# A change to a kernel

A Trainium2 kernel in raw Bass. Each change is traced through the code before it is run; then its result is given, and at the end why.

## The inputs

From the reference program:

~~~python
kernel_name = 'mk_xattn_ffn_d2_seqx_r8_d050d2'
~~~

The reference program's inputs, by name, type and shape:

~~~text
x: float32 [16, 128, 128]
ctx_1024: float32 [16, 128, 128]
fside_BxSx4_0: float32 [16, 128, 4]
L0_xattn_Wq: float32 [1024, 128]
L0_xattn_bq: float32 [1024]
L0_xattn_Wk: float32 [1024, 128]
L0_xattn_bk: float32 [1024]
L0_xattn_Wv: float32 [1024, 128]
L0_xattn_bv: float32 [1024]
L0_xattn_Wo: float32 [128, 1024]
L0_xattn_bo: float32 [128]
L0_xattn_Wg: float32 [16, 8]
L0_xattn_bg: float32 [16]
L0_ffn_w1: float32 [512, 128]
L0_ffn_b1: float32 [512]
L0_ffn_w2: float32 [128, 512]
L0_ffn_b2: float32 [128]
L1_xattn_igate_kernel: float32 [384, 8]
L1_xattn_igate_bias: float32 [8]
L1_xattn_fgate_kernel: float32 [384, 8]
L1_xattn_fgate_bias: float32 [8]
L1_ffn_router_w: float32 [128, 16]
L1_ffn_gate_w: float32 [16, 128, 64]
L1_ffn_up_w: float32 [16, 128, 64]
L1_ffn_down_w: float32 [16, 64, 128]
L1_ffn_shared_gate_w: float32 [128, 128]
L1_ffn_shared_up_w: float32 [128, 128]
L1_ffn_shared_down_w: float32 [128, 128]
~~~

## The kernel

This version passes the check below. Parts that the changes do not touch are left out, as marked.

~~~python
from contextlib import ExitStack
import math
import concourse.bass as bass
from concourse import mybir
F32 = mybir.dt.float32
BF16 = mybir.dt.bfloat16
F16 = mybir.dt.float16
# ... lines 8 to 14 stand in the diff
DK = 64
HD = H0 * DK
CH = HD // P
# ... lines 18 to 25 left out
H1 = 8
HW1 = P // H1
GH1 = H1 // 2
STACK = 3 * HW1
# ... lines 30 to 35 left out
ROUND = 1.5 * 2.0 ** 23
# ... lines 37 to 40 left out
W_UP = 64.0
# ... lines 42 to 44 left out
def after(eng, sem, value):
    if isinstance(value, int) and value <= 0:
        return
    eng.wait_ge(sem, value)
class Order:
    def __init__(self, sem):
        self.eng, self.sem, self.n = None, sem, 0
    def on(self, eng):
        self.eng = eng
        return self
    def add(self, ins):
        self.n += 1
        ins.then_inc(self.sem, 1)
    def sync(self):
        self.eng.wait_ge(self.sem, self.n)
    def then(self, ins):
        self.add(ins)
        self.sync()
# ... lines 63 to 73 left out
def build(nc, T, out, stage):
    ctx = ExitStack()
    with ctx:
        def sb(name, shape, dt=F32, where=ctx):
            return where.enter_context(nc.sbuf_tensor(name, shape, dt))
        x_sb = sb("x_sb", [P, B, P])
        ctx_sb = sb("ctx_sb", [P, B, P])
        ctxT2 = sb("ctxT2", [P, 2, B, P], F16)
        ident = sb("ident", [P, P])
        identb = sb("identb", [P, P], BF16)
        bnst = sb("bnst", [P, B, 6])
        mv = sb("mv", [P, B, 2])
        rstd = sb("rstd", [P, B])
        steps = dict(dve=Order(ctx.enter_context(nc.semaphore("dve_order"))),
                     pool=Order(ctx.enter_context(nc.semaphore("pool_order"))),
                     asked=ctx.enter_context(nc.semaphore("sqrt_asked")),
                     shift=sb("ln_shift", [P, B]),
                     shift_ready=ctx.enter_context(nc.semaphore("ln_shift_ready")),
                     dve_xn=ctx.enter_context(nc.semaphore("dve_xn")),
                     act_xn=ctx.enter_context(nc.semaphore("act_xn")),
                     given=ctx.enter_context(nc.semaphore("sqrt_given")),
                     spent=[])
        later = dict(
# ... lines 97 to 103 left out
            q2=sb("q2", [P, FC, P], BF16),
            moe_w=sb("moe_w", [P, 3, NC, P]),
            rw=sb("rw", [P, E1]),
# ... lines 107 to 112 stand in the diff
            moe_lo=ctx.enter_context(nc.semaphore("moe_lo")),
            q_ready=ctx.enter_context(nc.semaphore("ffn_q_ready")),
        )
        for_attention = ExitStack()
        with for_attention:
            attention_phases(nc, T, sb, for_attention, x_sb, ctx_sb, ctxT2, ident, identb, bnst, mv, rstd,
                             later, steps)
        with ExitStack() as for_mlstm:
            ahead = dict(
                kS=sb("kS", [P, GH1, B, P], F16, for_mlstm),
                rowW=sb("rowW", [P, B // 4, H1, P], BF16, for_mlstm),
                rowX=sb("rowX", [P, B // 4, H1, P], BF16, for_mlstm),
                kS_in=for_mlstm.enter_context(nc.semaphore("ml_kS_in")),
                rows_set=for_mlstm.enter_context(nc.semaphore("ml_rows_set")),
# ... lines 127 to 133 stand in the diff
                                ahead)
        if stage >= 4:
            with ExitStack() as scope:
                moe_phase(nc, sb, scope, x_sb, ident, identb, bnst, mv, rstd, steps, later, out)
        else:
            s_out = ctx.enter_context(nc.semaphore("s_out"))
            with nc.Block() as block:
                @block.sync
                def _(sp):
                    sp.dma_start(out.rearrange("b s d -> s b d"), x_sb[:]).then_inc(s_out, 16)
                    sp.wait_ge(s_out, 16)
def attention_phases(nc, T, sb, scope, x_sb, ctx_sb, ctxT2, ident, identb, bnst, mv, rstd, later, steps):
# ... lines 146 to 169 left out
def prepare_phase(nc, T, sb, scope, x_sb, ctx_sb, ctxT2, ident, identb, bnst, mv, rstd, steps,
                  xT2, wT2, woT, kron2, spin, spun, biasT, bo_row, beta, alpha, gamma, least2,
                  arg, turns, whole, wave, emb2, vx2):
    def sem(name):
        steps["spent"].append(nc.alloc_semaphore(name=name))
        return steps["spent"][-1]
    raw = sb("raw", [P, 4, CH, P], F32, scope)
    xn = sb("xn", [P, B, P], F32, scope)
    box = sb("box", [P, B, 4], F32, scope)
    place = sb("place", [P, B, 4], F32, scope)
# ... lines 180 to 221 left out
        sem(n) for n in ("x_in", "ctx_in", "wo_in", "box_in", "wgh_in", "bias_in"))
    w_in = [sem(f"w{k}_in") for k in range(3)]
    ident_ready, ones_ready, delta_ready = sem("ident_ready"), sem("ones_ready"), sem("delta_ready")
    lnshift_ready, xn_dve, xn_act, xn_pool = (
        sem(n) for n in ("lnshift_ready", "xn_dve", "xn_act", "xn_pool"))
    boxes_ready, repeat_ready, kinds_ready, beta_psum, beta_ready, picked_psum, picked_read, sizes_ready = (
        sem(n) for n in ("boxes_ready", "repeat_ready", "kinds_ready", "beta_psum", "beta_ready", "picked_psum", "picked_read", "sizes_ready"))
    tr_psum, hi_ready, lo_ready, wo_ready = sem("tr_psum"), sem("hi_ready"), sem("lo_ready"), sem("wo_ready")
    dist_ready, square_ready, clip_ready, log_ready, frac_ready, wave_ready, emb_hi, bias_psum, biasT_ready, bo_psum = (
        sem(n) for n in ("dist_ready", "square_ready", "clip_ready", "log_ready", "frac_ready", "wave_ready",
                         "emb_hi", "bias_psum", "biasT_ready", "bo_psum"))
    phase_ready, sizes_psum, angle_ready, rounds_ready, spin_ready, spin_floor, spin_hi_ready, spin2_ready = (
        sem(n) for n in ("phase_ready", "sizes_psum", "angle_ready", "rounds_ready", "spin_ready", "spin_floor",
                         "spin_hi_ready", "spin2_ready"))
    wider_ready, wider_psum, mix_read, mix2_ready, mixer_ready, spun_psum, spun_hi_ready, spun_ready, wgp_ready = (
        sem(n) for n in ("wider_ready", "wider_psum", "mix_read", "mix2_ready", "mixer_ready", "spun_psum",
                         "spun_hi_ready", "spun_ready", "wgp_ready"))
    XN_ACT, XN_POOL = 1, 1
    XN_DVE = 4 - XN_ACT - XN_POOL
    def halves(n):
# ... lines 242 to 259 left out
    with nc.Block() as block:
        @block.sync
        def _(sp):
            sp.dma_start(box[:], T["fside_BxSx4_0"].rearrange("b s c -> s b c")).then_inc(box_in, 16)
            sp.dma_start(x_sb[:], T["x"].rearrange("b s d -> s b d")).then_inc(x_in, 16)
            sp.dma_start(ctx_sb[:], T["ctx_1024"].rearrange("b s d -> s b d")).then_inc(ctx_in, 16)
            for k, name in enumerate(("L0_xattn_Wq", "L0_xattn_Wk", "L0_xattn_Wv")):
                sp.dma_start(raw[:, k], T[name].rearrange("(c p) d -> p c d", p=P)).then_inc(w_in[k], 16)
            sp.dma_start(raw[:, 3], T["L0_xattn_Wo"].rearrange("p (c d) -> p c d", d=P)).then_inc(wo_in, 16)
        @block.scalar
        def _(act):
            act.dma_start(wgh[:, 0:8], T["L0_xattn_Wg"]).then_inc(wgh_in, 16)
            with nc.allow_non_contiguous_dma(reason="16 words of bg, once"):
                act.dma_start(wgh[:, 8:9], T["L0_xattn_bg"].rearrange("(h o) -> h o", o=1)).then_inc(wgh_in, 16)
# ... lines 274 to 290 left out
            def evacuate(n):
                act.wait_ge(tr_psum, n + 1)
                hi, _, up = halves(n)
                nc.scalar.activation(hi, psT[:, n % 3], ACT.Copy, scale=up).then_inc(hi_ready, 1)
            def evacuate_wo(n):
                act.wait_ge(tr_psum, n + 1)
                nc.scalar.activation(woT[:, 4 * n - 56:4 * n - 52], psT[:, n % 3], ACT.Copy,
                                     scale=1.0 / W_UP).then_inc(wo_ready, 1)
# ... lines 299 to 307 left out
            nc.scalar.activation(rstd[:], rstd[:], ACT.Sqrt).then_inc(steps["given"], 1)
# ... lines 309 to 318 left out
            for t in range(4):
                b = 4 * t + 3
                nc.scalar.activation(xn[:, b], x_sb[:, b], ACT.Identity, bias=lnshift[:, b:b + 1],
                                     scale=rstd[:, b:b + 1]).then_inc(xn_act, 1)
# ... lines 323 to 340 left out
        def _(pool):
# ... lines 342 to 355 left out
            pool.dma_start(bo_in[:], T["L0_xattn_bo"].rearrange("(o n) -> o n", o=1)
                           .to_broadcast([P, P])).then_inc(bias_in, 16)
# ... lines 358 to 382 left out
        def _(dve):
# ... lines 384 to 473 left out
            def low_half(n):
                dve.wait_ge(hi_ready, n + 1)
                hi, lo, up = halves(n)
# ... lines 477 to 616 left out
def attention_loop(nc, T, sb, scope, x_sb, ctxT2, identb, ident, bnst, mv, later, steps,
                   xT2, wT2, woT, kron2, spin, spun, biasT, bo_row, beta, alpha, gamma, least2,
                   arg, turns, whole, wave, emb2, vx2):
    def sem(name):
        return scope.enter_context(nc.semaphore(name))
# ... lines 622 to 630 left out
    def bank(name):
        return scope.enter_context(nc.psum_tensor(name, [P, HG, P], F32))
# ... lines 633 to 638 left out
        sem(n) for n in ("qp_psum", "q_ready", "kp_psum", "k_ready", "vp_psum", "vhi_ready", "v_ready"))
    max_psum, negmax_ready, score_psum, prob_ready, geo_psum, gprob_ready, gphi_ready, gplo_ready = (
        sem(n) for n in ("max_psum", "negmax_ready", "score_psum", "prob_ready", "geo_psum", "gprob_ready",
                         "gphi_ready", "gplo_ready"))
    pv_psum, rsum_ready, att_ready, attT_psum, attT_ready, op_psum, x1_ready, stat_ready = (
        sem(n) for n in ("pv_psum", "rsum_ready", "att_ready", "attT_psum", "attT_ready", "op_psum",
                         "x1_ready", "stat_ready"))
    dist_ready, square_ready, clip_ready, log_ready, turns_ready, whole_ready, frac_ready = (
        sem(n) for n in ("geo_dist_ready", "geo_square_ready", "geo_clip_ready", "geo_log_ready", "geo_turns_ready", "geo_whole_ready",
                         "geo_frac_ready"))
# ... lines 649 to 663 left out
    with nc.Block() as block:
# ... lines 665 to 710 left out
        def _(pe):
            mm_ = nc.tensor.matmul
# ... lines 713 to 857 left out
        def _(act):
# ... lines 859 to 898 left out
            def exponentials(b, u):
                act.wait_ge(score_psum, UN * b + u + 1)
                after(act, gprob_ready, UN * b + u - 1)
                nc.scalar.activation(prob[:, u % 2], psS[u % 2][:], ACT.Exp,
                                     scale=DK ** -0.5 / W_UP ** 2).then_inc(prob_ready, 1)
# ... lines 904 to 945 left out
        def _(dve):
            v = nc.vector
            def neg_max(b, u):
                dve.wait_ge(max_psum, UN * b + u + 1)
                after(dve, score_psum, UN * b + u - 1)
                v.tensor_reduce(negmax[:, u % 2], psM[u % 2][:], AX.X, ALU.max, negate=True).then_inc(negmax_ready, 1)
# ... lines 952 to 971 left out
            def v_lo(b, par, half):
                dve.wait_ge(vhi_ready, 2 * b + half + 1)
                v.tensor_tensor(vx2[:, par, 1, 8 * half:8 * half + 8, 0:DK],
                                aux[half][:].rearrange("p a m -> p (a m)").rearrange("p (h e) -> p h e", e=DK),
                                vx2[:, par, 0, 8 * half:8 * half + 8, 0:DK], ALU.subtract).then_inc(v_ready, 1)
            def residual(b):
                dve.wait_ge(op_psum, b + 1)
                dve.wait_ge(x_biased, 4)
                v.tensor_tensor(x_sb[:, b], x_sb[:, b], aux[0][:, 0], ALU.add).then_inc(x1_ready, 1)
                dve.wait_ge(x1_ready, b + 1)
                v.bn_stats(bnst[:, b], x_sb[:, b]).then_inc(stat_ready, 1)
                v.tensor_reduce(later["rowmax"][:, b], x_sb[:, b], AX.X, ALU.max).then_inc(max_ready, 1)
# ... lines 984 to 999 left out
            def fraction(g, par):
                dve.wait_ge(whole_ready, g - 1)
                dve.wait_ge(turns_ready, g - 1)
                v.scalar_tensor_tensor(out=flat(whole[:, par]), in0=flat(whole[:, par]), scalar=ROUND,
                                       in1=flat(turns[:, par]), op0=ALU.subtract,
                                       op1=ALU.subtract).then_inc(frac_ready, 1)
# ... lines 1006 to 1078 left out
def expert_halves(later):
    found = []
    for k in range(3):
        found.append((later["moe_w"][:, k].rearrange("p c d -> p (c d)"),
                      later["moe_w2"][:, k, 0].rearrange("p c d -> p (c d)"),
                      later["moe_w2"][:, k, 1].rearrange("p c d -> p (c d)")))
    found.append((later["rw"][:], later["rw2"][:, 0], later["rw2"][:, 1]))
    return found
# ... lines 1087 to 1089 left out
def layernorm_all(v, steps, count, order, dve, first, bnst, mv, rstd, eps=LN_EPS):
    aggregate(v, order, mv, bnst, range(first, B))
    order.sync()
    v.tensor_scalar(rstd[:], mv[:, :, 1], eps, None, ALU.add).then_inc(steps["asked"], 1)
    dve.wait_ge(steps["given"], count)
    order.then(v.reciprocal(rstd[:], rstd[:]))
    v.scalar_tensor_tensor(out=steps["shift"][:], in0=mv[:, :, 0], scalar=-1.0, in1=rstd[:], op0=ALU.mult,
                           op1=ALU.mult).then_inc(steps["shift_ready"], 1)
ACT_XN = 1
def dve_normalises(v, steps, t, xn, x_sb, mv, rstd):
    for b in range(4 * t, 4 * t + 4 - ACT_XN):
        v.tensor_scalar(xn[:, b], x_sb[:, b], mv[:, b, 0:1], rstd[:, b:b + 1],
                        ALU.subtract, ALU.mult).then_inc(steps["dve_xn"], 1)
def act_normalises(nc, act, steps, phase, xn, x_sb, rstd):
    act.wait_ge(steps["shift_ready"], phase)
    for b in range(B):
        if b % 4 >= 4 - ACT_XN:
            nc.scalar.activation(xn[:, b], x_sb[:, b], ACT.Identity, bias=steps["shift"][:, b:b + 1],
                                 scale=rstd[:, b:b + 1]).then_inc(steps["act_xn"], 1)
def wait_normalised(pe, steps, phase, t):
# ... lines 1110 to 1123 stand in the diff
    def sem(name):
        return scope.enter_context(nc.semaphore(name))
    q1, q2, b1, b2, ws, q_ready = (later[k] for k in ("q1", "q2", "b1", "b2", "ws", "q_ready"))
# ... lines 1127 to 1131 left out
    xn = sb("xn2", [P, B, P], F32, scope)
# ... lines 1133 to 1137 left out
    top = sb("top", [P, 2], F32, scope)
    topall = sb("topall", [P, 2], F32, scope)
# ... lines 1140 to 1142 left out
    round_ = sb("round_", [P, 1], F32, scope)
    psT = [scope.enter_context(nc.psum_tensor(f"psFT{i}", [P, TG, P], F32)) for i in range(2)]
    psW = scope.enter_context(nc.psum_tensor("psFW", [P, FC, 2 * P], BF16))
    psH = [scope.enter_context(nc.psum_tensor(f"psFH{i}", [P, TG * P], F32)) for i in range(2)]
# ... lines 1147 to 1154 stand in the diff
                         "ffn_sc1_ready"))
    hr_ready, hq_ready, y_psum, sc2_ready, row_psum, row_ready, y_done = (
        sem(n) for n in ("ffn_hr_ready", "ffn_hq_ready", "ffn_y_psum", "ffn_sc2_ready", "ffn_row_psum",
                         "ffn_row_ready", "ffn_y_done"))
# ... lines 1159 to 1186 stand in the diff
            nc.scalar.activation(rstd[:], rstd[:], ACT.Sqrt).then_inc(steps["given"], 1)
            act.wait_ge(qT_psum, 1)
            nc.scalar.copy(q1T[:], psW[:, :, 0:P]).then_inc(qT_ready, 1)
            act_normalises(nc, act, steps, 1, xn, x_sb, rstd)
            act.wait_ge(qT_psum, 2)
            nc.scalar.copy(q2T[:], psW[:, :, 0:P]).then_inc(qT_ready, 1)
            act.wait_ge(inv_ready, 1)
            for t in range(NT):
                act.wait_ge(xT_psum, t + 1)
                if t >= 2:
                    act.wait_ge(xq_ready, t - 1)
# ... lines 1198 to 1206 left out
            act.wait_ge(inv_ready, 2)
            for t in range(NT):
                for c in range(BY_ACT[t]):
                    nc.scalar.activation(hid[:, t, c], hid[:, t, c], ACT.Identity, bias=round_[:, 0:1],
                                         scale=inv[:, 1:2]).then_inc(hr_ready, 1)
            act.wait_ge(later["moe_in"], 16 * 7)
            for raw, hi, _ in expert_halves(later):
                nc.scalar.activation(hi, raw, ACT.Copy, scale=W_UP).then_inc(later["moe_hi"], 1)
        @block.vector
        def _(dve):
# ... lines 1217 to 1223 stand in the diff
                v.engine_nop().then_inc(inv_ready, 1)
            layernorm_all(v, steps, 2, order, dve, B - 1, bnst, mv, rstd)
            rowmax = later["rowmax"][:].rearrange("p b o -> p (b o)")
            order.then(v.tensor_tensor(rowmax, rowmax, mv[:, :, 0], ALU.subtract))
            order.then(v.tensor_tensor(rowmax, rowmax, rstd[:], ALU.mult))
            v.tensor_reduce(top[:, 0:1], rowmax, AX.X, ALU.max).then_inc(top_ready, 1)
            for t in range(NT):
                dve_normalises(v, steps, t, xn, x_sb, mv, rstd)
                if t == 0:
                    scales(0)
            def quant_bias(bias, sc, rc):
                order.then(v.reciprocal(rc, sc))
                order.then(v.tensor_tensor(bias, bias, rc, ALU.mult))
                order.then(v.tensor_scalar(bias, bias, ROUND, None, ALU.add))
                order.then(v.tensor_scalar(bias, bias, ROUND, None, ALU.subtract))
                order.then(v.tensor_tensor(bias, bias, sc, ALU.mult))
            for t in range(NT):
                dve.wait_ge(xf_ready, t + 1)
                order.then(v.tensor_scalar(xf[:, t % 2], xf[:, t % 2], 255.0, ROUND, ALU.min, ALU.add))
                v.tensor_scalar(xq[:, TG * t:TG * t + TG].rearrange("p b d -> p (b d)"), xf[:, t % 2], ROUND,
                                None, ALU.subtract).then_inc(xq_ready, 1)
# ... lines 1245 to 1248 left out
            for n in range(NT * FC):
                dve.wait_ge(hid_ready, n + 1)
                order.add(v.tensor_reduce(hmax[:, n:n + 1], hid[:, n // FC, n % FC], AX.X, ALU.max))
            order.sync()
            v.tensor_reduce(top[:, 1:2], hmax[:], AX.X, ALU.max).then_inc(top_ready, 1)
            scales(1)
            def rounded(t):
                for c in range(BY_ACT[t], FC):
                    order.add(v.tensor_scalar(hid[:, t, c], hid[:, t, c], inv[:, 1:2], ROUND, ALU.mult, ALU.add))
            def whole(t):
                order.sync()
                dve.wait_ge(hr_ready, sum(BY_ACT[:t + 1]))
                v.tensor_scalar(hq[:, t], hid[:, t], ROUND, 255.0, ALU.subtract, ALU.min).then_inc(hq_ready, 1)
            def scaled(t):
# ... lines 1263 to 1268 stand in the diff
                    order.add(v.bn_stats(bnst[:, b], x_sb[:, b]))
            rounded(0)
            order.then(v.tensor_scalar(sc2[:, 0:1], ws[:, FC:], step[:, 1:2], None, ALU.mult))
# ... lines 1272 to 1276 left out
            v.tensor_copy(row2[:], psR[:]).then_inc(row_ready, 1)
            rounded(1)
            whole(1)
            rounded(2)
            whole(2)
# ... lines 1282 to 1297 stand in the diff
                    pe.wait_ge(qT_ready, k)
# ... lines 1299 to 1304 stand in the diff
                    pe.wait_ge(xf_ready, t - 1)
                for j in range(TG):
                    mm = nc.tensor.transpose(psT[t % 2][:, j], xn[:, TG * t + j], ident[:])
                mm.then_inc(xT_psum, 1)
            pe.wait_ge(qT_ready, 2)
            for t in range(NT):
                pe.wait_ge(xq_ready, t + 1)
                for c in range(FC):
                    n = FC * t + c
                    if n >= 2:
# ... lines 1315 to 1320 stand in the diff
            mm.then_inc(row_psum, 1)
            for t in range(NT):
                pe.wait_ge(hq_ready, t + 1)
                if t >= 2:
                    pe.wait_ge(y_ready, t - 1)
                for j in range(TG):
                    for c in range(FC):
                        mm = mm_(psY[t % 2][:, j], hq[:, t, c, j * P:(j + 1) * P], q2T[:, c],
                                 start=(c == 0), stop=(c == FC - 1))
                mm.then_inc(y_psum, 1)
def mlstm_phase(nc, T, sb, scope, x_sb, ctx_sb, ctxT2, ident, identb, bnst, mv, rstd, steps, later, ahead):
    G = 2
    GH = H1 // G
    VW = HW1 + 1
    RING = 3
    PARTS = ((0, 0), (0, 1), (1, 0))
    def sem(name):
# ... lines 1338 to 1346 stand in the diff
    zeros = sb("zeros", [P, P], F32, scope)
    ones = sb("ones", [P, P], F32, scope)
    csum = sb("csum", [P, P], F32, scope)
# ... lines 1350 to 1355 left out
    eguard = sb("eguard", [P, B, H1], F32, scope)
    future = sb("future", [P, P], BF16, scope)
    qS = sb("qS", [P, GH, B, P], F16, scope)
    kS, rowW, rowX = ahead["kS"], ahead["rowW"], ahead["rowX"]
    v2 = sb("v2", [P, 2, B, H1, VW], F16, scope)
    decay = sb("decay", [P, G, GH, P], F32, scope)
    cmat = sb("cmat", [P, 2, G, GH, P], F32, scope)
    cmat2 = sb("cmat2", [P, 2, 2, G, GH, P], F16, scope)
    num = sb("num", [P, B, H1, VW], F32, scope)
    square = sb("square", [P, 2, H1, HW1], F32, scope)
    msq = sb("msq", [P, B, H1], F32, scope)
    factor = sb("factor", [P, B, H1], F32, scope)
    tmp = sb("tmp3", [P, B, H1], F32, scope)
    qS_in = sem("ml_qS_in")
    peak_in = [sem(f"ml_peak_in{k}") for k in range(4)]
    gain_in = [sem(f"ml_gain_in{k}") for k in range(4)]
    def place(b):
        return 4 * (b % 4) + b // 4
    def row_of(a, k, row):
        at = 32 * k + row
        return a[at:at + 1].rearrange("o b h q -> o (b h) q")
    with ExitStack() as prep, nc.Block() as block:
        psT = [prep.enter_context(nc.psum_tensor(f"psMT{i}", [P, 4, P], F32)) for i in range(2)]
# ... lines 1379 to 1385 stand in the diff
        abs_ready, soft_ready, gain_ready, guard_ready, guard_psum, eg_ready, vhi_ready = (
            sem(n) for n in ("ml_abs_ready", "ml_soft_ready", "ml_gain_ready", "ml_guard_ready",
# ... lines 1388 to 1401 stand in the diff
                for part in range(NSPLIT):
                    sp.dma_start(row_of(rowX, k, part), peak3[32 * k:32 * k + 32, part]).then_inc(peak_in[k], 16)
        @block.gpsimd
        def _(pool):
# ... lines 1406 to 1408 left out
            order.add(g.memset(v2[:, 0, :, :, HW1:], 1.0))
            order.add(g.memset(v2[:, 1, :, :, HW1:], 0.0))
            order.sync()
            order.add(g.affine_select(out=future[:], in_=future[:], compare_op=ALU.is_gt, fill=0.0,
                                      base=0, pattern=[[-1, P]], channel_multiplier=1))
# ... lines 1414 to 1419 stand in the diff
            order.then(g.tensor_copy(gain3[:, 1], gain_left[:]))
            order.then(g.tensor_tensor(gain_left[:], gain_left[:], gain3[:, 1], ALU.subtract))
            g.tensor_copy(gain3[:, 2], gain_left[:]).then_inc(gain_parts, 1)
            pool.wait_ge(gain_parts, 1)
            for k in range(4):
                for part in range(NSPLIT):
                    pool.dma_start(row_of(rowW, k, NSPLIT + part),
                                   gain3[32 * k:32 * k + 32, part]).then_inc(gain_in[k], 16)
        @block.scalar
        def _(act):
            act.wait_ge(steps["asked"], 3)
            nc.scalar.activation(rstd[:], rstd[:], ACT.Sqrt).then_inc(steps["given"], 1)
            nc.scalar.preload_act_table(ACT.Exp)
            act_normalises(nc, act, steps, 2, xn, x_sb, rstd)
            for t in range(4):
                act.wait_ge(qT_psum, t + 1)
                nc.scalar.copy(qT2[:, 0, 4 * t:4 * t + 4], psT[t % 2][:]).then_inc(qhi_ready, 1)
            nc.scalar.copy(v2[:, 0, :, :, 0:HW1],
                           ctx_sb[:].rearrange("p b (h e) -> p b h e", h=H1)).then_inc(vhi_ready, 1)
# ... lines 1439 to 1444 left out
            nc.scalar.activation(eguard[:].rearrange("p b h -> p (b h)"), psE[:], ACT.Exp,
                                 scale=-1.0).then_inc(eg_ready, 1)
        @block.vector
# ... lines 1448 to 1471 stand in the diff
                                       in1=gb[:, k].unsqueeze(1).to_broadcast([P, B, H1]), op0=ALU.mult,
                                       op1=ALU.add).then_inc(gates_ready, 1)
            dve.wait_ge(gatesT_psum, 1)
# ... lines 1475 to 1478 left out
            order.then(v.tensor_tensor(low[:], low[:], soft[:], ALU.subtract))
            order.then(v.tensor_tensor_scan(csum[:], ones[:], low[:], 0.0, ALU.mult, ALU.add))
            v.tensor_tensor(gain[:], psF[:, 0], csum[:], ALU.subtract).then_inc(gain_ready, 1)
# ... lines 1482 to 1484 left out
            dve.wait_ge(guard_ready, 1)
            for part in range(NSPLIT):
                v.tensor_copy(peak3[:, part], peak[:]).then_inc(parts_ready, 1)
# ... lines 1488 to 1496 stand in the diff
                    pe.wait_ge(qlo_ready, t - 1)
# ... lines 1498 to 1511 stand in the diff
                mm = nc.tensor.transpose(psF[:, k], gates[:, k].rearrange("p b h -> p (b h)"), ident[:])
            mm.then_inc(gatesT_psum, 1)
            pe.wait_ge(guard_ready, 1)
            nc.tensor.transpose(psE[:], guard[:], ident[:]).then_inc(guard_psum, 1)
    with ExitStack() as loop, nc.Block() as block:
        psA = [loop.enter_context(nc.psum_tensor(f"psMA{i}", [P, GH, P], F32)) for i in range(RING)]
        psS = [loop.enter_context(nc.psum_tensor(f"psMS{i}", [P, GH, P], F32)) for i in range(RING)]
        psN = [loop.enter_context(nc.psum_tensor(f"psMN{i}", [P, H1, VW], F32)) for i in range(2)]
# ... lines 1520 to 1522 left out
        sq_ready, ms_ready, x_ready, y_ready = (sem(n) for n in ("ml_sq_ready", "ml_ms_ready", "ml_x_ready",
# ... lines 1524 to 1527 left out
        def _(pool):
            for b in range(B):
                for g in range(G):
                    pool.wait_ge(chi_ready, G * b + g + 1)
                    nc.gpsimd.tensor_tensor(cmat2[:, b % 2, 1, g], cmat[:, b % 2, g], cmat2[:, b % 2, 0, g],
                                            ALU.subtract).then_inc(clo_ready, 1)
            for t in range(4):
                bs = slice(4 * t, 4 * t + 4)
                pool.wait_ge(y_ready, t + 1)
                nc.gpsimd.tensor_tensor(x_sb[:, bs], x_sb[:, bs], xn[:, bs], ALU.add).then_inc(x_ready, 1)
        @block.tensor
        def _(pe):
            mm_ = nc.tensor.matmul
            def exponents(b):
                at = 32 * (b % 4)
# ... lines 1543 to 1550 left out
                for g in range(G):
                    n = G * b + g
                    for j in range(GH):
                        mm = mm_(psA[n % RING][:, j], rowW[at:at + 2 * NSPLIT, b // 4, 2 * j + g],
                                 rowX[at:at + 2 * NSPLIT, b // 4, 2 * j + g], start=False, stop=(j == GH - 1),
                                 skip_group_check=True)
                    mm.then_inc(a_psum, 1)
            def scores(b):
                after(pe, c_ready, G * b + 1 - RING + 1)
                for j in range(GH):
                    for g in range(G):
                        at = 64 * g
                        mm = mm_(psS[(G * b + g) % RING][:, j], kS[at:at + STACK, j, b], qS[at:at + STACK, j, b],
                                 start=True, stop=True)
                        if j == GH - 1:
                            mm.then_inc(s_psum, 1)
            def values(b):
                pe.wait_ge(clo_ready, G * b + G)
                after(pe, n_ready, b - 1)
                for h in range(H1):
                    for c_part, v_part in PARTS:
                        mm = mm_(psN[b % 2][:, h], cmat2[:, b % 2, c_part, h % 2, h // 2], v2[:, v_part, b, h],
                                 start=(h == 0 and c_part + v_part == 0), stop=(h == H1 - 1 and c_part == 1),
                                 skip_group_check=True)
                mm.then_inc(n_psum, 1)
            pe.wait_ge(qS_in, 16 * 6 * GH)
            pe.wait_ge(ahead["kS_in"], 16 * 6 * GH)
            for b in range(B):
                exponents(b)
                scores(b)
                if b >= 1:
                    values(b - 1)
# ... lines 1583 to 1608 left out
        def _(dve):
# ... lines 1610 to 1623 left out
            def mean_squares(b):
                dve.wait_ge(sq_ready, b + 1)
                v.tensor_reduce(msq[:, b], square[:, b % 2], AX.X, ALU.add).then_inc(ms_ready, 1)
# ... lines 1627 to 1649 left out
            v.tensor_scalar(tmp[:], tmp[:], 1.0 / HW1, 1e-6, ALU.mult, ALU.add).then_inc(steps["asked"], 1)
# ... lines 1651 to 1653 left out
            def statistics(t):
                dve.wait_ge(x_ready, t + 1)
                for b in range(4 * t, 4 * t + 4):
                    order.add(v.bn_stats(bnst[:, b], x_sb[:, b]))
            for t in range(4):
                bs = slice(4 * t, 4 * t + 4)
                v.tensor_tensor(xn[:, bs].rearrange("p b (h e) -> p b h e", h=H1), num[:, bs, :, 0:HW1],
                                factor[:, bs].unsqueeze(3).to_broadcast([P, 4, H1, HW1]),
                                ALU.mult).then_inc(y_ready, 1)
# ... lines 1663 to 1667 left out
def moe_phase(nc, sb, scope, x_sb, ident, identb, bnst, mv, rstd, steps, later, out):
    TG = 4
    NT = B // TG
# ... lines 1671 to 1674 left out
    PARTS = ((0, 0), (0, 1), (1, 0))
    def sem(name):
        return scope.enter_context(nc.semaphore(name))
    w2 = later["moe_w2"]
    rw2 = later["rw2"]
    xn = sb("xn4", [P, B, P], F32, scope)
# ... lines 1681 to 1697 left out
    psC = [scope.enter_context(nc.psum_tensor(f"psEC{i}", [P, TG * P], F32)) for i in range(BANKS)]
# ... lines 1699 to 1701 left out
    psR = psC[0][:, 0:B * E1].rearrange("p (b e) -> p b e", b=B)
    const_ready, xT_psum, xhi_ready, xlo_ready, r_psum, shifted, exp_ready = (
        sem(n) for n in ("moe_const_ready", "moe_xT_psum", "moe_xhi_ready", "moe_xlo_ready", "moe_r_psum",
                         "moe_shifted", "moe_exp_ready"))
# ... lines 1706 to 1708 left out
    gu_psum, g_ready, prod_ready, c_psum, inter_ready, hi_ready, lo_ready, down_done, y_ready, stored = (
        sem(n) for n in ("moe_gu_psum", "moe_g_ready", "moe_prod_ready", "moe_c_psum", "moe_inter_ready",
                         "moe_hi_ready", "moe_lo_ready", "moe_down_done", "moe_y_ready", "moe_stored"))
# ... lines 1712 to 1726 left out
    with nc.Block() as block:
        @block.sync
        def _(sp):
            for t in range(NT):
                sp.wait_ge(y_ready, NT + t + 1)
                sp.dma_start(out[TG * t:TG * t + TG].rearrange("b s d -> s b d"),
                             x_sb[:, TG * t:TG * t + TG]).then_inc(stored, 16)
            sp.wait_ge(stored, 16 * NT)
        @block.gpsimd
        def _(pool):
# ... lines 1737 to 1750 left out
            def low(t):
                pool.wait_ge(hi_ready, t + 1)
                nc.gpsimd.tensor_tensor(inter2[:, t, 1], inter[:, t], inter2[:, t, 0],
                                        ALU.subtract).then_inc(sh_lo, 1)
            def residual(t, copied):
                pool.wait_ge(y_copied, copied)
                nc.gpsimd.tensor_tensor(rows(x_sb, t), rows(x_sb, t), rows(xn, t), ALU.add).then_inc(y_ready, 1)
# ... lines 1758 to 1764 left out
            for t in range(NT - 1):
                pool.wait_ge(y_ready, NT + t)
                residual(t, NT + t + 1)
        @block.scalar
        def _(act):
            act.wait_ge(steps["asked"], 5)
            nc.scalar.activation(rstd[:], rstd[:], ACT.Sqrt).then_inc(steps["given"], 1)
# ... lines 1772 to 1777 left out
            nc.scalar.activation(prob[:], rest[:], ACT.Exp, scale=1.0 / W_UP).then_inc(exp_ready, 1)
# ... lines 1779 to 1786 left out
            def copy_y(bank, t):
                nc.scalar.activation(rows(xn, t), bank[:], ACT.Copy, scale=W_UP ** -2).then_inc(y_copied, 1)
# ... lines 1789 to 1795 left out
            def gate(n, e):
# ... lines 1797 to 1838 left out
        def _(dve):
# ... lines 1840 to 1904 left out
            xs = flat(rows(x_sb, NT - 1))
# ... lines 1906 to 1908 left out
        def _(pe):
            mm_ = nc.tensor.matmul
# ... lines 1911 to 2018 left out
~~~

## The check

Each version is built for the chip and then run in the instruction-level simulator with its race detector on. The run must end, and the outputs must be finite and agree with the reference within bounds. A version can fail by a data race, a semaphore race, a deadlock, NaN or inf, wrong values, a read of memory that it has not written, or a refusal by the build. The simulator fills memory that was never written with NaN and refuses most reads of bytes that still belong to an earlier tile.

## Change 1, to the kernel above

~~~diff
--- before.py
+++ after.py
@@ -8,7 +8,6 @@
 ALU = mybir.AluOpType
 ACT = mybir.ActivationFunctionType
 AX = mybir.AxisListType
-RMAX = bass.bass_isa.ReduceOp.max
 P = 128
 B = 16
 H0 = 16
@@ -107,6 +106,9 @@
             moe_w2=sb("moe_w2", [P, 3, 2, NC, P], F16),
             rw2=sb("rw2", [P, 2, E1], F16),
             rowmax=sb("rowmax", [P, B, 1]),
+            gk=sb("gk", [P, 3, 2, H1]),
+            gb=sb("gb", [P, 2, H1]),
+            gate_in=ctx.enter_context(nc.semaphore("gate_in")),
             ffn_in=ctx.enter_context(nc.semaphore("ffn_in")),
             moe_in=ctx.enter_context(nc.semaphore("moe_in")),
             moe_hi=ctx.enter_context(nc.semaphore("moe_hi")),
@@ -127,7 +129,7 @@
             )
             if stage >= 2:
                 with ExitStack() as scope:
-                    ffn_phase(nc, sb, scope, x_sb, ctxT2, ident, identb, bnst, mv, rstd, steps, later, ahead)
+                    ffn_phase(nc, T, sb, scope, x_sb, ctxT2, ident, identb, bnst, mv, rstd, steps, later, ahead)
             if stage >= 3:
                 with ExitStack() as scope:
                     mlstm_phase(nc, T, sb, scope, x_sb, ctx_sb, ctxT2, ident, identb, bnst, mv, rstd, steps, later,
@@ -1110,14 +1112,13 @@
     groups = B // 4 * (phase - 1) + t + 1
     pe.wait_ge(steps["dve_xn"], (4 - ACT_XN) * groups)
     pe.wait_ge(steps["act_xn"], ACT_XN * groups)
-def stack_parts(eng, dest, halves, order, sem):
+def stack_part(eng, dest, halves, place, part, sem):
     for c in range(GH1):
         for a in range(2):
             row = HW1 * (2 * c + a)
-            for s, part in enumerate(order):
-                at = 64 * a + HW1 * s
-                eng.dma_start(dest[at:at + HW1, c], halves[row:row + HW1, part]).then_inc(sem, 16)
-def ffn_phase(nc, sb, scope, x_sb, ctxT2, ident, identb, bnst, mv, rstd, steps, later, ahead):
+            at = 64 * a + HW1 * place
+            eng.dma_start(dest[at:at + HW1, c], halves[row:row + HW1, part]).then_inc(sem, 16)
+def ffn_phase(nc, T, sb, scope, x_sb, ctxT2, ident, identb, bnst, mv, rstd, steps, later, ahead):
     TG = 4
     NT = B // TG
     BY_ACT = (2, 2, 2, FC)
@@ -1147,8 +1148,8 @@
     psY = [scope.enter_context(nc.psum_tensor(f"psFY{i}", [P, TG, P], F32)) for i in range(2)]
     psR = scope.enter_context(nc.psum_tensor("psFR", [P, 2, P], F32))
     y_ready = sem("ffn_y_ready")
-    top_ready, topall_ready, inv_ready, qT_psum, qT_ready, b2_added = (
-        sem(n) for n in ("ffn_top_ready", "ffn_topall_ready", "ffn_inv_ready", "ffn_qT_psum", "ffn_qT_ready",
+    top_ready, top_psum, inv_ready, qT_psum, qT_ready, b2_added = (
+        sem(n) for n in ("ffn_top_ready", "ffn_top_psum", "ffn_inv_ready", "ffn_qT_psum", "ffn_qT_ready",
                          "ffn_b2_added"))
     xT_psum, xf_ready, xq_ready, h_psum, hid_ready, sc1_ready = (
         sem(n) for n in ("ffn_xT_psum", "ffn_xf_ready", "ffn_xq_ready", "ffn_h_psum", "ffn_hid_ready",
@@ -1159,28 +1160,26 @@
     with nc.Block() as block:
         @block.sync
         def _(sp):
-            stack_parts(sp, ahead["kS"], ctxT2, (0, 0, 1), ahead["kS_in"])
+            gk, gb, w_in = later["gk"], later["gb"], later["gate_in"]
+            for k, name in enumerate(("L1_xattn_igate", "L1_xattn_fgate")):
+                with nc.allow_non_contiguous_dma(reason="small gate weights, once"):
+                    sp.dma_start(gk[:, :, k], T[name + "_kernel"].rearrange("(s p) h -> p s h", p=P)).then_inc(w_in, 16)
+                sp.dma_start(gb[:, k], T[name + "_bias"].rearrange("(o h) -> o h", o=1)
+                             .to_broadcast([P, H1])).then_inc(w_in, 16)
+            for place, part in enumerate((0, 0, 1)):
+                stack_part(sp, ahead["kS"], ctxT2, place, part, ahead["kS_in"])
         @block.gpsimd
         def _(pool):
             order = steps["pool"].on(pool)
-            order.add(nc.gpsimd.memset(round_[:], ROUND))
-            for k in range(2):
-                pool.wait_ge(top_ready, k + 1)
-                order.sync()
-                nc.gpsimd.partition_all_reduce(topall[:, k:k + 1], top[:, k:k + 1], P, RMAX).then_inc(topall_ready, 1)
-                if k == 0:
-                    nc.gpsimd.memset(ahead["rowW"][:], -1.0).then_inc(ahead["rows_set"], 1)
-                    nc.gpsimd.memset(ahead["rowX"][:], 1.0).then_inc(ahead["rows_set"], 1)
+            order.then(nc.gpsimd.memset(round_[:], ROUND))
+            pool.wait_ge(xq_ready, NT)
+            nc.gpsimd.memset(ahead["rowW"][:], -1.0).then_inc(ahead["rows_set"], 1)
+            nc.gpsimd.memset(ahead["rowX"][:], 1.0).then_inc(ahead["rows_set"], 1)
             pool.wait_ge(row_ready, 1)
             for t in range(NT):
                 xs = x_sb[:, TG * t:TG * t + TG]
                 nc.gpsimd.tensor_tensor(xs, xs, row2[:, 1].unsqueeze(1).to_broadcast([P, TG, P]),
                                         ALU.add).then_inc(b2_added, 1)
-            for t in range(NT):
-                xs = x_sb[:, TG * t:TG * t + TG]
-                pool.wait_ge(b2_added, t + 1)
-                pool.wait_ge(y_ready, t + 1)
-                nc.gpsimd.tensor_tensor(xs, xs, xn[:, TG * t:TG * t + TG], ALU.add).then_inc(y_done, 1)
         @block.scalar
         def _(act):
             act.wait_ge(steps["asked"], 2)
@@ -1217,7 +1216,8 @@
             v = nc.vector
             order = steps["dve"].on(dve)
             def scales(k):
-                dve.wait_ge(topall_ready, k + 1)
+                dve.wait_ge(top_psum, k + 1)
+                order.then(v.tensor_reduce(topall[:, k:k + 1], psR[:, 0], AX.X, ALU.max))
                 order.then(v.tensor_scalar(step[:, k:k + 1], topall[:, k:k + 1], Q_EPS, 1.0 / 255.0,
                                            ALU.max, ALU.mult))
                 order.then(v.reciprocal(inv[:, k:k + 1], step[:, k:k + 1]))
@@ -1263,6 +1263,11 @@
                 dve.wait_ge(y_psum, t + 1)
                 v.tensor_tensor(xn[:, TG * t:TG * t + TG], psY[t % 2][:],
                                 row2[:, 0].unsqueeze(1).to_broadcast([P, TG, P]), ALU.mult).then_inc(y_ready, 1)
+            def residual(t):
+                dve.wait_ge(b2_added, t + 1)
+                dve.wait_ge(y_ready, t + 1)
+                xs = x_sb[:, TG * t:TG * t + TG]
+                v.tensor_tensor(xs, xs, xn[:, TG * t:TG * t + TG], ALU.add).then_inc(y_done, 1)
             def statistics(t):
                 dve.wait_ge(y_done, t + 1)
                 for b in range(TG * t, TG * t + TG):
@@ -1282,16 +1287,21 @@
             dve.wait_ge(row_ready, 1)
             scaled(0)
             whole(3)
-            for t in range(NT):
-                if t:
-                    scaled(t)
-                    statistics(t - 1)
+            residual(0)
+            for t in range(1, NT):
+                scaled(t)
+                statistics(t - 1)
+                residual(t)
             order.sync()
             aggregate(v, order, mv, bnst, range(B - TG))
             statistics(NT - 1)
         @block.tensor
         def _(pe):
             mm_ = nc.tensor.matmul
+            def widest(k):
+                pe.wait_ge(top_ready, k + 1)
+                mm_(psR[:, 0], top[:, k:k + 1].to_broadcast([P, P]), ident[:], start=True,
+                    stop=True).then_inc(top_psum, 1)
             for k, q in enumerate((q1, q2)):
                 pe.wait_ge(q_ready, k + 1)
                 if k:
@@ -1299,6 +1309,8 @@
                 for c in range(FC):
                     mm = nc.tensor.transpose(psW[:, c, 0:P], q[:, c], identb[:])
                 mm.then_inc(qT_psum, 1)
+                if k == 0:
+                    widest(0)
             for t in range(NT):
                 wait_normalised(pe, steps, 1, t)
                 if t >= 2:
@@ -1315,6 +1327,7 @@
                         pe.wait_ge(hid_ready, n - 1)
                     mm_(psH[n % 2][:], q1T[:, c], xq[:, TG * t:TG * t + TG], start=True,
                         stop=True).then_inc(h_psum, 1)
+            widest(1)
             pe.wait_ge(sc2_ready, 1)
             for k in range(2):
                 mm = mm_(psR[:, k], sc2[:, k:k + 1].to_broadcast([P, P]), ident[:], start=True, stop=True)
@@ -1338,9 +1351,8 @@
         return scope.enter_context(nc.semaphore(name))
     xn = sb("xn3", [P, B, P], F32, scope)
     qT2 = sb("qT2", [P, 2, B, P], F16, scope)
-    gk = sb("gk", [P, 3, 2, H1], F32, scope)
+    gk, gb = later["gk"], later["gb"]
     gk2 = sb("gk2", [P, 2, 3, 2 * H1], F16, scope)
-    gb = sb("gb", [P, 2, H1], F32, scope)
     gates = sb("gates", [P, 2, B, H1], F32, scope)
     low = sb("low", [P, P], F32, scope)
     soft = sb("soft", [P, P], F32, scope)
@@ -1379,7 +1391,7 @@
         psI = prep.enter_context(nc.psum_tensor("psMI", [P, B, 2, H1], F32))
         psF = prep.enter_context(nc.psum_tensor("psMF", [P, 2, P], F32))
         psE = prep.enter_context(nc.psum_tensor("psME", [P, P], F32))
-        w_in, parts_ready, gain_parts = sem("ml_w_in"), sem("ml_parts_ready"), sem("ml_gain_parts")
+        parts_ready, gain_parts = sem("ml_parts_ready"), sem("ml_gain_parts")
         qT_psum, qhi_ready, qlo_ready, gk_ready, gate_psum, gates_ready, gatesT_psum = (
             sem(n) for n in ("ml_qT_psum", "ml_qhi_ready", "ml_qlo_ready", "ml_gk_ready", "ml_gate_psum",
                              "ml_gates_ready", "ml_gatesT_psum"))
@@ -1388,14 +1400,9 @@
                              "ml_guard_psum", "ml_eg_ready", "ml_vhi_ready"))
         @block.sync
         def _(sp):
-            for k, name in enumerate(("L1_xattn_igate", "L1_xattn_fgate")):
-                with nc.allow_non_contiguous_dma(reason="small gate weights, once"):
-                    sp.dma_start(gk[:, :, k], T[name + "_kernel"].rearrange("(s p) h -> p s h", p=P)).then_inc(w_in, 16)
-                sp.dma_start(gb[:, k], T[name + "_bias"].rearrange("(o h) -> o h", o=1)
-                             .to_broadcast([P, H1])).then_inc(w_in, 16)
             sp.wait_ge(qhi_ready, 4)
-            sp.wait_ge(qlo_ready, 4)
-            stack_parts(sp, qS, qT2, (0, 1, 0), qS_in)
+            stack_part(sp, qS, qT2, 0, 0, qS_in)
+            stack_part(sp, qS, qT2, 2, 0, qS_in)
             sp.wait_ge(parts_ready, NSPLIT)
             sp.wait_ge(ahead["rows_set"], 2)
             for k in range(4):
@@ -1414,6 +1421,8 @@
             pool.wait_ge(vhi_ready, 1)
             order.add(g.tensor_tensor(v2[:, 1, :, :, 0:HW1], ctx_sb[:].rearrange("p b (h e) -> p b h e", h=H1),
                                       v2[:, 0, :, :, 0:HW1], ALU.subtract))
+            pool.wait_ge(qlo_ready, 4)
+            stack_part(pool, qS, qT2, 1, 1, qS_in)
             pool.wait_ge(gain_ready, 1)
             order.then(g.tensor_copy(gain3[:, 0], gain[:]))
             order.then(g.tensor_tensor(gain_left[:], gain[:], gain3[:, 0], ALU.subtract))
@@ -1448,24 +1457,20 @@
         def _(dve):
             v = nc.vector
             order = steps["dve"].on(dve)
+            dve.wait_ge(later["gate_in"], 16 * 4)
+            flat_gk = gk[:].rearrange("p s k h -> p s (k h)")
+            order.then(v.tensor_scalar(gk2[:, 0], flat_gk, W_UP, None, ALU.mult))
+            v.scalar_tensor_tensor(out=gk2[:, 1], in0=flat_gk, scalar=W_UP, in1=gk2[:, 0], op0=ALU.mult,
+                                   op1=ALU.subtract).then_inc(gk_ready, 1)
             layernorm_all(v, steps, 3, order, dve, B - 4, bnst, mv, rstd)
             for t in range(4):
                 dve_normalises(v, steps, t, xn, x_sb, mv, rstd)
             order.add(v.memset(zeros[:], 0.0))
             order.add(v.memset(ones[:], 1.0))
-            dve.wait_ge(w_in, 16 * 4)
-            flat_gk = gk[:].rearrange("p s k h -> p s (k h)")
-            order.then(v.tensor_scalar(gk2[:, 0], flat_gk, W_UP, None, ALU.mult))
-            v.scalar_tensor_tensor(out=gk2[:, 1], in0=flat_gk, scalar=W_UP, in1=gk2[:, 0], op0=ALU.mult,
-                                   op1=ALU.subtract).then_inc(gk_ready, 1)
             for t in range(4):
                 dve.wait_ge(qhi_ready, t + 1)
                 v.tensor_tensor(qT2[:, 1, 4 * t:4 * t + 4], psT[t % 2][:], qT2[:, 0, 4 * t:4 * t + 4],
                                 ALU.subtract).then_inc(qlo_ready, 1)
-            for n, (raw, hi, lo) in enumerate(expert_halves(later)):
-                dve.wait_ge(later["moe_hi"], n + 1)
-                v.scalar_tensor_tensor(out=lo, in0=raw, scalar=W_UP, in1=hi, op0=ALU.mult,
-                                       op1=ALU.subtract).then_inc(later["moe_lo"], 1)
             dve.wait_ge(gate_psum, 1)
             for k in range(2):
                 v.scalar_tensor_tensor(out=gates[:, k], in0=psI[:, :, k], scalar=1.0 / W_UP,
@@ -1488,9 +1493,23 @@
                 dve.wait_ge(parts_ready, part + 1)
                 if part < NSPLIT - 1:
                     order.then(v.tensor_tensor(peak[:], peak[:], peak3[:, part], ALU.subtract))
+            for n, (raw, hi, lo) in enumerate(expert_halves(later)):
+                dve.wait_ge(later["moe_hi"], n + 1)
+                v.scalar_tensor_tensor(out=lo, in0=raw, scalar=W_UP, in1=hi, op0=ALU.mult,
+                                       op1=ALU.subtract).then_inc(later["moe_lo"], 1)
         @block.tensor
         def _(pe):
             mm_ = nc.tensor.matmul
+            def gate_products(b, s, src):
+                for x_part, w_part in PARTS:
+                    mm = mm_(psI[:, place(b)].rearrange("p k h -> p (k h)"), src[:, x_part, b], gk2[:, w_part, s],
+                             start=(b == 0 and s == 1 and x_part + w_part == 0),
+                             stop=(b == B - 1 and s == 0 and x_part == 1), skip_group_check=True)
+                return mm
+            pe.wait_ge(gk_ready, 1)
+            for b in range(B):
+                for s in (1, 2):
+                    gate_products(b, s, ctxT2)
             for t in range(4):
                 wait_normalised(pe, steps, 2, t)
                 if t >= 2:
@@ -1498,14 +1517,9 @@
                 for j in range(4):
                     mm = nc.tensor.transpose(psT[t % 2][:, j], xn[:, 4 * t + j], ident[:])
                 mm.then_inc(qT_psum, 1)
-            pe.wait_ge(gk_ready, 1)
             pe.wait_ge(qlo_ready, 4)
             for b in range(B):
-                for s, src in enumerate((ctxT2, ctxT2, qT2)):
-                    for x_part, w_part in PARTS:
-                        mm = mm_(psI[:, place(b)].rearrange("p k h -> p (k h)"), src[:, x_part, b],
-                                 gk2[:, w_part, (1, 2, 0)[s]], start=(b == 0 and s == 0 and x_part + w_part == 0),
-                                 stop=(b == B - 1 and s == 2 and x_part == 1), skip_group_check=True)
+                mm = gate_products(b, 0, qT2)
             mm.then_inc(gate_psum, 1)
             pe.wait_ge(gates_ready, 2)
             for k in range(2):
~~~

### Trace

1. The hunks in order.
   - `RMAX` is deleted.
   - `gk` [P,3,2,8], `gb` [P,2,8] and semaphore `gate_in` move into `later`.
   - `ffn_phase` gains `T`.
   - `stack_parts` becomes `stack_part`, which handles one part per call.
   - `topall_ready` is replaced by `top_psum`.
   - FFN sync queue: four gate DMAs, then three `stack_part` calls into `kS`.
   - FFN Pool: `round_` memset, a wait on `xq_ready`, two row memsets and the b2 adds. Both all-reduces and the residual adds go.
   - FFN DVE: `scales` reduces `psR[:, 0]`, and `residual(t)` is new.
   - FFN PE: `widest(0)` and `widest(1)` write `psR[:, 0]`.
   - mLSTM: `gk`/`gb` come from `later`, `qS` stacking is split between SP and Pool, the `gk2` split moves earlier, and the expert low halves move last. Gate products on `ctxT2` run before the transposes.

2. `widest(k)`: `mm_(psR[:, 0], top[:, k:k+1].to_broadcast([P, P]), ident[:], start=True, stop=True)`. Here out[m, n] = sum over p of top[p]·ident[p, n] = top[n], so every partition holds all 128 maxima. The reduce over X into `topall[:, k:k+1]` then gives the global maximum everywhere. Both operands are fp32 in SBUF and the output is 512 bytes in one bank. The shape is legal, and DVE may read PSUM. The values are right.

3. Can the uses of bank `psR` collide?
   - `widest(0)` waits for `top_ready` 1. DVE reads after `top_psum` 1, through `order.then`, which waits for the read to complete.
   - `widest(1)` waits for `top_ready` 2, which comes from the reduce of `hmax` after `order.sync()`, so after that read.
   - The `sc2` row matmuls wait for `sc2_ready`. The printed start of the `sc2` calculation follows `scales(1)`, whose read was waited for; the increment itself is in omitted lines.
   No collision appears in the printed order.

4. Can PE and DVE block each other? PE at k=0 does the q1 transposes and then waits for `top_ready` 1. That needs DVE's `layernorm_all` with `given` 2, which ACT supplies before its wait on `qT_psum`. DVE normalises t=0, waits for `top_psum` 1 and continues. At the end PE issues all NT·FC hidden matmuls before `widest(1)`, and DVE's second `top_ready` needs only `hid_ready`. There is no cycle.

5. The removed all-reduce takes `topall_ready` with it. What else did that semaphore order? Formerly Pool ran `order.add(memset(round_))`, then `order.sync()`, then the all-reduce with `then_inc(topall_ready, 1)`. DVE waited for `topall_ready` and then raised `inv_ready`, and ACT waited for that. So ACT's `bias=round_[:, 0:1]` was ordered after the memset through Pool → DVE → ACT.

6. The new chain to the same read. ACT does `act.wait_ge(inv_ready, 2)` and then, for t=0, c=0, reads `round_` as the bias.
   - `inv_ready` 2 comes from DVE's `scales(1)`, behind `top_psum` 2 from PE, behind `top_ready` 2 from DVE, behind `hid_ready`, `h_psum`, `xq_ready` and `xf_ready`. The printed producers in this chain are DVE, PE and ACT.
   - Pool's printed increments are its own order semaphore, `rows_set` and `b2_added`.
   - `order.then(nc.gpsimd.memset(round_[:], ROUND))` makes only Pool wait, since `sync` calls `self.eng.wait_ge`.
   - `pool.wait_ge(xq_ready, NT)` brings an edge into Pool, not out of it.

7. Could another Pool edge reach ACT before that read? `b2_added` is consumed in DVE's `residual(0)`, after `whole(3)`. `whole(0)` already waits for `hr_ready` ≥ 2, which ACT raises by the very activations that read `round_`, so this edge is too late. `rows_set` is waited for by SP in the next phase. The block start comes before the memset, so it orders nothing after it. The Trainium skill's architecture overview says engines run in parallel and synchronise only through semaphores, so the memset's early place on Pool's queue gives ACT no order. ACT lines 1198 to 1206 are left out; the printed passing code had its edge through `topall_ready`, and no printed line replaces it. The write of `round_` by Pool and its read by ACT are unordered. This follows to a failure.

8. Residual on DVE. For t=0: `scaled(0)`, `whole(3)`, then `residual(0)`, which waits for `b2_added` 1 and `y_ready` 1. For t=1: `scaled(1)`, `statistics(0)` on `y_done` 1, `residual(1)`. For t=3: `scaled(3)`, `statistics(2)`, `residual(3)`; after the aggregate, `statistics(3)` waits for `y_done` 4. Pool's b2 adds need only `xq_ready` 4 and `row_ready`, both raised earlier by DVE. Each slice is written, waited for and read in order.

9. Gate loads. Four DMAs of 16 give `gate_in` 64, and DVE waits for `16 * 4` before reading `gk`. The later read of `gb` is on the same DVE stream after that wait. `gk2[:, 0]` is closed by `order.then` before the subtraction, and `gk_ready` 1 gates PE. The growth of 256 bytes per partition is small.

10. Stacking. Each `stack_part` issues GH1·2 = 8 DMAs, and three calls make 24. `kS_in` and `qS_in` therefore reach 384 = `16 * 6 * GH` with GH = 4. For `qS`, places 0 and 2 take part 0 and place 1 takes part 1, matching the old (0, 1, 0). SP reads `qT2[:, 0]` after `qhi_ready` 4; Pool reads `qT2[:, 1]` after `qlo_ready` 4. Two queues share `qS_in`, but the only printed wait is for the full total. That count closes.

11. Gate products. `start` is set at b=0, s=1, parts (0, 0), the first matmul into `psI`, which is 1 KiB in one bank. It clears that bank's bits once; later matmuls overwrite clear columns or add. The transposes in between go to the `psT` banks. The s=0 products come after `qlo_ready` 4, and the last one raises `gate_psum`. Each product pairs `ctxT2` with weight slots 1 and 2 and `qT2` with 0, as before. The sums are the same.

12. The expert low halves now run last in the same DVE stream. They still wait for `moe_hi` n+1, raised by ACT in the FFN phase, and no printed wait inside this phase needs `moe_lo`. The row memsets still raise `rows_set` twice before SP's wait.

13. Weighing: values, counts, banks and waits hold in the printed code. The one break is `round_`: its only printed path from Pool's memset to ACT's bias read went through `topall_ready`, now gone. The memset will usually finish long before, so the numbers may be right, but the race detector looks for order and not timing. The forecast is a data race on `round_`, with doubt only from the omitted ACT lines.

Verdict before the run: it fails with a data race (chance of passing: 9 in 100).

### Result

The version failed with a data race.

~~~text
RaceCondition: Single-core race (core 0)
READ(round_) without proper synchronization with prior op WRITE(round_) which is Pool instruction #111, but this READ is only synchronized with Pool instructions through #110.
Prior Instruction I-4619 :  PL Memset out=[dt.float32@round__set:[[1, 128], [1, 1]]] mode=Const constant=1262485504  update:S[pool_order]++1
Current Instruction I-4687 : ACT Activation wait:S[ffn_inv_ready]>=2 out=[dt.float32@hid_set:[[8192, 128], [1, 512]]] in=[dt.float32@hid_set:[[8192, 128], [1, 512]], dt.float32@round__set:[[1, 128], [1, 1]], dt.float32@inv_set+1:[[2, 128], [1, 1]], 0] func=ActivationFunctionType.Identity  update:S[ffn_hr_ready]++1
~~~

## Trying a fix

Steps 5 to 7 found it. Pool instruction #111 is the `round_` memset, which raises `pool_order`; the ACT read waiting for `ffn_inv_ready` >= 2 knows Pool only through #110. A repair must supply an order edge; putting the memset on DVE, ahead of every `inv_ready` increment, gives one.

~~~diff
--- before.py
+++ after.py
@@ -1172,5 +1172,4 @@
         def _(pool):
             order = steps["pool"].on(pool)
-            order.then(nc.gpsimd.memset(round_[:], ROUND))
             pool.wait_ge(xq_ready, NT)
             nc.gpsimd.memset(ahead["rowW"][:], -1.0).then_inc(ahead["rows_set"], 1)
@@ -1223,4 +1222,5 @@
                 order.then(v.reciprocal(inv[:, k:k + 1], step[:, k:k + 1]))
                 v.engine_nop().then_inc(inv_ready, 1)
+            order.then(v.memset(round_[:], ROUND))
             layernorm_all(v, steps, 2, order, dve, B - 1, bnst, mv, rstd)
             rowmax = later["rowmax"][:].rearrange("p b o -> p (b o)")
~~~

DVE now writes `round_` and waits for it through `order.then` before it raises `inv_ready`, on which ACT already waits. Both order counts are kept at build time, so they follow the move, and DVE waits on nothing new from another engine. The space is unchanged. The remaining risk is a second fault that the first race hid, in the split stacking or the earlier gate products; the trace found none there. Chance of passing: 86 in 100.

The patched version stopped with an error in the simulator.

~~~text
RuntimeError: Attempt to update semaphore #135 ml_qS_in in software dma but it must start at 0 and instead its value is 64
~~~

### A second try, on top of the first

The `round_` race no longer shows; a second fault of the change does. Formerly SP alone raised `ml_qS_in`. Now SP issues places 0 and 2 after `qhi_ready` 4, 16 DMAs of 16, and Pool adds place 1 through its software DMA after `qlo_ready` 4. The simulator wants a semaphore at 0 when software DMA first updates it, but finds 64, the sum of four completed increments of 16. This matches the Trainium skill's DMA page: one dedicated semaphore, 0 at first DMA use. The offending line is `stack_part(pool, qS, qT2, 1, 1, qS_in)`. Pool needs its own semaphore, and PE's wait must split: SP's 256 is `16 * 4 * GH`, Pool's 128 is `16 * 2 * GH`. That keeps the two-queue stacking. No other printed semaphore is shared so: `peak_in` is SP's, `gain_in` Pool's.

~~~diff
--- before.py
+++ after.py
@@ -1380,4 +1380,5 @@
     tmp = sb("tmp3", [P, B, H1], F32, scope)
     qS_in = sem("ml_qS_in")
+    qS_lo_in = sem("ml_qS_lo_in")
     peak_in = [sem(f"ml_peak_in{k}") for k in range(4)]
     gain_in = [sem(f"ml_gain_in{k}") for k in range(4)]
@@ -1423,5 +1424,5 @@
                                       v2[:, 0, :, :, 0:HW1], ALU.subtract))
             pool.wait_ge(qlo_ready, 4)
-            stack_part(pool, qS, qT2, 1, 1, qS_in)
+            stack_part(pool, qS, qT2, 1, 1, qS_lo_in)
             pool.wait_ge(gain_ready, 1)
             order.then(g.tensor_copy(gain3[:, 0], gain[:]))
@@ -1588,5 +1589,6 @@
                                  skip_group_check=True)
                 mm.then_inc(n_psum, 1)
-            pe.wait_ge(qS_in, 16 * 6 * GH)
+            pe.wait_ge(qS_in, 16 * 4 * GH)
+            pe.wait_ge(qS_lo_in, 16 * 2 * GH)
             pe.wait_ge(ahead["kS_in"], 16 * 6 * GH)
             for b in range(B):
~~~

Only Pool raises the new semaphore, so SP's increments are not on it when its first DMA is issued. The counts close: 16 DMAs give 256 on `qS_in`, 8 give 128 on `qS_lo_in`, and PE waits for both before `scores` reads `qS`. One more semaphore should fit, since the change freed `ml_w_in`. The remaining risks are a left-out wait for the old total and a later fault that this stop hid. Chance of passing: 85 in 100.

The patched version passed the check.

The run confirms both cures together in the simulator; the patched version was not run on a chip. The `round_` memset leaves Pool for DVE, which now waits for it; the split stacking stays. That 64 is "the sum of four completed increments" is an inference: the message gives only the value. "The change freed `ml_w_in`" misses that the change added `gate_in`, so that swap frees none.

## Why change 1 failed

The rule for the first fault comes from the message and from the Trainium skill's architecture overview: engines synchronise only through semaphores. Before the change, Pool's `order.sync()` ahead of the all-reduce and DVE's wait for `topall_ready` protected the read. The hazard is real on a chip, but Pool's memset is issued early and ACT's read follows long work, so harm there is possible and unlikely; not run.

The second rule comes from the simulator's error, which asks that a semaphore be at 0 when a software DMA first updates it, and from the Trainium skill's DMA page: a semaphore for DMA is dedicated and is at 0 at its first DMA use. Several DMAs of Pool's queue may share one, as those on `gain_in` do. The run shows only that the simulator refuses the shared semaphore; it does not show what a chip would do with it. Before the change SP issued every `qS` stacking DMA, so no software DMA touched that semaphore. A correct final total does not satisfy this rule.

The trace in hindsight. The forecast was right. Step 6 decided it, with step 5 naming the lost path and step 7 ruling out `b2_added`.

Step 10 missed the second fault. Its arithmetic holds, 16 + 8 DMAs of 16 making 384, and it noticed that "Two queues share `qS_in`", but it took the single wait for the full total as enough. The first try's run shows that the shared semaphore itself is refused. So step 13's "The one break is `round_`" is false.

Step 7 admitted that ACT lines were left out, and step 3 that the `sc2_ready` increment was; the first message settles the former only.

To carry over. When a cross-engine operation is moved to another engine and its semaphore is dropped, list every earlier read or write that the semaphore also ordered, such as a constant's memset, and check that each still has a path of waits to what follows it. Where none is left, add a wait or move the operation to an engine whose waits already order it. When some DMAs of a group move to Pool's queue, give them their own semaphore, starting at 0, and split the wait.
